# A change to a kernel

A Trainium2 kernel in raw Bass. Each change is traced through the code before it is run; then its result is given, and at the end why.

## The inputs

From the reference program:

~~~python
kernel_name = 'mk_recurrent_d1_jaxref_r4_d7a39b'
~~~

The reference program's inputs, by name, type and shape:

~~~text
L0_attn_hidden_states: float32 [4, 1024, 512]
L0_attn_w_qkvz: float32 [6144, 512]
L0_attn_w_ba: float32 [32, 512]
L0_attn_conv_w: float32 [4096, 4]
L0_attn_dt_bias: float32 [16]
L0_attn_A_log: float32 [16]
L0_attn_norm_weight: float32 [128]
L0_attn_w_out: float32 [512, 2048]
L0_ffn_w_router: float32 [512]
L0_ffn_b_router: float32 []
L0_ffn_norm1_w: float32 [512]
L0_ffn_wv: float32 [512, 512]
L0_ffn_bv: float32 [512]
L0_ffn_wo: float32 [512, 512]
L0_ffn_norm2_w: float32 [512]
L0_ffn_w_gate: float32 [512, 1408]
L0_ffn_w_up: float32 [512, 1408]
L0_ffn_w_down: float32 [1408, 512]
~~~

## The kernel

This version passes the check below. Parts that the changes do not touch are left out, as marked.

~~~python
from contextlib import ExitStack
import numpy as np
import concourse.bass as bass
from concourse import mybir
ALU = mybir.AluOpType
ACT = mybir.ActivationFunctionType
F32 = mybir.dt.float32
F16 = mybir.dt.float16
P = 128
BATCH, T, D = 4, 1024, 512
KT = D // P
FF = 1408
FT = FF // P
NUM_K, NUM_V, TAPS = 8, 16, 4
REP = NUM_V // NUM_K
GROUPS = 2
GK, GV = NUM_K // GROUPS, NUM_V // GROUPS
ROWS_K = 2 * P + 2 * REP * P
GROWS = GK * ROWS_K
HALO = TAPS - 1
W_SPANS = {"k": (0, GK * P), "q": (GK * P, 2 * GK * P), "v": (2 * GK * P, (2 * GK + GV) * P), "z": ((2 * GK + GV) * P, GROWS)}
PADT = T + HALO
TILE = 256
CPT = TILE // P
WIN = TILE + HALO
FTILE = 512
UNITS_F = BATCH * T // FTILE
HEADS = 4
KPB = HEADS // REP
NB = GV // HEADS
TPB, CPB = T // TILE, T // P
PASSES = GROUPS * BATCH
TILES, CHUNKS = PASSES * TPB, PASSES * CPB
UNITS, UPB = CHUNKS * NB, CPB * NB
HALF_TILES, HALF_CHUNKS = TILES // GROUPS, CHUNKS // GROUPS
LEVELS = 7
# ... lines 37 to 44 left out
C_ID, C_GT, C_ONE, C_LE = range(4)
N_CONST = 4
M_LT, M_LE, M_ID, M_NEG, M_L0T, M_L0, M_EVEN = range(7)
N_MASK = M_EVEN + (LEVELS - 1) // 2
def constants():
# ... lines 50 to 59 left out
    for lv in range(LEVELS):
# ... lines 61 to 63 left out
        keep = (np.eye(P) - off) / SCALED
        if lv == 0:
            m[:, M_L0], m[:, M_L0T] = keep, keep.T
# ... lines 67 to 83 stand in the diff
        mhalf = sb("mhalf", [P, NJ])
        xn, h = sb("xn", [P, 2, NJ, D]), sb("h", [P, 2, NJ, D])
        junk, junk2, junk3 = (sb(n, [P, D], F16) for n in ("junk", "junk2", "junk3"))
        stats, mv = sb("stats", [P, NJ, 6]), sb("mv", [P, NJ, 2])
        rstd, ssq, r1 = sb("rstd", [P, NJ]), sb("ssq", [P, NJ]), sb("r1", [P, NJ])
        score, routed, kept = sb("score", [P, NJ]), sb("routed", [P, 3, NJ]), sb("kept", [P, 3, NJ])
        xt = sb("xt", [P, 2, KT, FTILE])
        ssh, r2 = sb("ssh", [P, NJ]), sb("r2", [P, NJ])
        h2 = sb("h2", [P, 2, D])
# ... lines 93 to 105 stand in the diff
        zeros += [(xt_d[:, k, BATCH * PADT:], zero[:, 0:tail]) for k in range(KT)]
# ... lines 107 to 128 stand in the diff
            dve.tensor_copy(cbias[:], bank[6][:]).then_inc(s["cb_sb"], 1)
        def pool_layernorm(pool, u):
            pool.wait_ge(s["mvs"], NJ * (u + 1))
            if u:
                pool.wait_ge(s["xnd"], NJ * u)
            pool.tensor_scalar(rstd[:], mv[:, :, 1], LN_EPS, None, ALU.add).then_inc(s["var"], 1)
            pool.wait_ge(s["var"], u + 1)
            pool.tensor_tensor(rstd[:], rstd[:], mhalf[:], ALU.pow).then_inc(s["rst"], 1)
# ... lines 137 to 139 left out
            pool.tensor_scalar(r1[:], ssq[:], 1.0 / D, RMS_EPS, ALU.mult, ALU.add).then_inc(s["r1a"], 1)
            pool.wait_ge(s["r1a"], u + 1)
            pool.tensor_tensor(r1[:], r1[:], mhalf[:], ALU.pow).then_inc(s["r1d"], 1)
        def pool_offset(pool, u, j):
            pool.wait_ge(s["xnd"], NJ * u + j + 1)
            if u == 0 and j == 0:
                pool.wait_ge(s["cb_sb"], 1)
            if u >= 2:
                pool.wait_ge(s["selw"], NJ * (u - 2) + j + 1)
            pool.tensor_tensor(h[:, u % 2, j, :], xn[:, u % 2, j, :], cbias[:], ALU.add).then_inc(s["xc"], 1)
        def pool_rms(pool, u, j):
# ... lines 151 to 154 left out
            pool.tensor_scalar(r2[:, j:j + 1], ssh[:, j:j + 1], 1.0 / D, RMS_EPS, ALU.mult, ALU.add).then_inc(s["r2a"], 1)
            pool.wait_ge(s["r2a"], n + 1)
            pool.tensor_tensor(r2[:, j:j + 1], r2[:, j:j + 1], mhalf[:, 0:1], ALU.pow).then_inc(s["r2d"], 1)
        def dve_stats(dve, u):
# ... lines 159 to 166 left out
            for j in range(NJ):
                dve.wait_ge(s["stat"], NJ * u + j + 1)
                dve.bn_aggr(mv[:, j, :], stats[:, j, :]).then_inc(s["mvs"], 1)
        def dve_normalise(dve, u):
            dve.wait_ge(s["rst"], u + 1)
            for j in range(NJ):
                rows = xn[:, u % 2, j, :]
                dve.tensor_scalar(rows, rows, mv[:, j, 0:1], rstd[:, j:j + 1], ALU.subtract, ALU.mult).then_inc(s["xnd"], 1)
        def dve_router(dve, u):
            if u == 0:
                dve.wait_ge(s["r_in"], 16 * len(route))
            for j in range(NJ):
                n, rows = NJ * u + j, xn[:, u % 2, j, :]
# ... lines 180 to 186 left out
                dve.tensor_tensor_reduce(junk[:], rows, rows, 1.0, 0.0, ALU.mult, ALU.add, ssq[:, j:j + 1]).then_inc(s["sqd"], 1)
                dve.tensor_tensor_reduce(junk2[:], rows, wr_sb[:], 1.0, 0.0, ALU.mult, ALU.add, score[:, j:j + 1]).then_inc(s["scr"], 1)
            dve.wait_ge(s["scr"], NJ * (u + 1))
            if u >= 3:
                dve.wait_ge(s["selw"], NJ * (u - 2))
            dve.tensor_scalar(routed[:, u % 3], score[:], br_sb[:, 0:1], 0.0, ALU.add, ALU.is_gt).then_inc(s["rtd"], 1)
            dve.wait_ge(s["rtd"], u + 1)
            dve.tensor_scalar(kept[:, u % 3], routed[:, u % 3], -1.0, 1.0, ALU.mult, ALU.add).then_inc(s["kpt"], 1)
# ... lines 195 to 201 stand in the diff
            for k in range(KT):
                i = pe.transpose(bank[0][:, k * P:(k + 1) * P], xn[:, u % 2, j, k * P:(k + 1) * P], ident[:])
            i.then_inc(s["trx"], 1)
        def act_columns(act, u, j):
            if u >= 2 and j == 0:
                act.wait_ge(s["a_ps"], NJ * (u - 1))
                act.wait_ge(s["xt_out"], 16 * (u - 1))
            act.wait_ge(s["trx"], NJ * u + j + 1)
            act.activation(xt[:, u % 2, :, j * P:(j + 1) * P], bank[0][:].rearrange("p (k c) -> p k c", k=KT), ACT.Copy).then_inc(s["xtd"], 1)
        def pe_attn(pe, u, j):
            n = NJ * u + j
            pe.wait_ge(s["xtd"], n + 1)
            if n == 0:
                pe.wait_ge(s["wvo_sb"], KT)
                pe.wait_ge(s["cb_sb"], 1)
            if n >= 2:
                pe.wait_ge(s["h_sb"], n - 1)
            if u >= 2 and j == 0:
                pe.wait_ge(s["selw"], NJ * (u - 1))
# ... lines 221 to 223 left out
        def dve_attn(dve, u, j):
# ... lines 225 to 228 left out
            rows = h[:, u % 2, j, :]
            dve.scalar_tensor_tensor(out=rows, in0=bank[6 + j % 2][:], scalar=r1[:, j:j + 1], in1=rows, op0=ALU.mult, op1=ALU.add).then_inc(s["h_sb"], 1)
# ... lines 231 to 238 left out
        def dve_norm2(dve, u, j):
            n = NJ * u + j
            dve.wait_ge(s["r2d"], n + 1)
            if n >= 2:
                dve.wait_ge(s["trh"], n - 1)
            dve.tensor_scalar(h2[:, j % 2, :], h[:, u % 2, j, :], r2[:, j:j + 1], None, ALU.mult).then_inc(s["h2s"], 1)
# ... lines 245 to 259 left out
        def dve_keep(dve, u, j):
            n = NJ * u + j
            rows, keep = xn[:, u % 2, j, :], h[:, u % 2, j, :]
# ... lines 263 to 285 left out
        def act_gate(act, u, f):
# ... lines 287 to 290 left out
            elif u:
                act.wait_ge(s["hid_sb"], FT * u)
            act.activation(gate[:, f % 2, :], bank[2 + f % 2][:], ACT.Silu).then_inc(s["g_act"], 1)
        def dve_hidden(dve, u, f):
            n = FT * u + f
            dve.wait_ge(s["u_ps"], n + 1)
            dve.wait_ge(s["g_act"], n + 1)
            if u and f == 0:
                dve.wait_ge(s["d_ps"], NJ * u)
            dve.tensor_tensor(hid[:, f, :], bank[4 + f % 2][:], gate[:, f % 2, :], ALU.mult).then_inc(s["hid_sb"], 1)
        def pe_down(pe, u, j):
            n = NJ * u + j
            if n == 0:
                pe.wait_ge(s["d_in"], 16)
            if n >= 2:
                pe.wait_ge(s["selw"], n - 1)
            if j == 0:
                pe.wait_ge(s["h_sb"], NJ * min(u + 2, UNITS_F))
                pe.wait_ge(s["hid_sb"], FT * (u + 1))
            for f in range(FT):
                i = pe.matmul(bank[6 + j % 2][:], hid[:, f, j * P:(j + 1) * P], wd_sb[:, f, :], start=(f == 0), stop=(f == FT - 1))
            i.then_inc(s["d_ps"], 1)
        def dve_select(dve, u, j):
            n = NJ * u + j
            if n >= 2:
                dve.wait_ge(s[f"g_out{j % 2}"], 16 * (n // 2))
            dve.wait_ge(s["hk"], n + 1)
            dve.wait_ge(s["d_ps"], n + 1)
            dve.scalar_tensor_tensor(out=sel[:, j % 2, :], in0=bank[6 + j % 2][:], scalar=routed[:, u % 3, j:j + 1], in1=h[:, u % 2, j, :],
                                     op0=ALU.mult, op1=ALU.add).then_inc(s["selw"], 1)
# ... lines 321 to 342 stand in the diff
                def load(u):
                    for j in range(NJ):
                        sp.dma_start(xn[:, u % 2, j, :], x[u * FTILE + j * P:u * FTILE + (j + 1) * P, :]).then_inc(s[f"x_in{j}"], 16)
                def columns_out(u):
# ... lines 347 to 368 stand in the diff
                for u in range(1, UNITS_F + 1):
                    if u < UNITS_F:
                        columns_out(u)
# ... lines 372 to 385 stand in the diff
                pool.memset(zero[:], 0.0).then_inc(s["z_set"], 1)
                pool.wait_ge(s["h_set"], 1)
                pool_layernorm(pool, 0)
                for u in range(UNITS_F):
                    for j in range(NJ):
                        pool_offset(pool, u, j)
                    for j in range(NJ):
                        pool_rms(pool, u, j)
                    if u + 1 < UNITS_F:
                        pool_layernorm(pool, u + 1)
            @block.vector
            def _(dve):
                dve_spread_bias(dve)
                for (kind, *i), u in order:
                    if kind == "stats":
                        dve_stats(dve, u)
                    elif kind == "normalise":
                        dve_normalise(dve, u)
                    elif kind == "router":
                        dve_router(dve, u)
                        if u == 0:
# ... lines 407 to 414 stand in the diff
                        dve_hidden(dve, u, *i)
                    elif kind == "down":
                        dve_select(dve, u, *i)
            @block.scalar
            def _(act):
                act_merge_weights(act)
                for (kind, *i), u in order:
                    if kind == "columns":
                        act_columns(act, u, *i)
                    elif kind == "attn":
                        act_squares(act, u, *i)
                    elif kind == "gate":
                        act_gate(act, u, *i)
                    elif kind == "down":
                        act_select(act, u, *i)
            @block.tensor
            def _(pe):
                pe_merge_weights(pe)
                for (kind, *i), u in order:
                    if kind == "columns":
                        pe_columns(pe, u, *i)
                    elif kind == "attn":
                        pe_attn(pe, u, *i)
                    elif kind == "back":
                        pe_back(pe, u, *i)
                    elif kind == "gate":
# ... lines 441 to 448 stand in the diff
EXP, SILU = {"decay", "gate", "gates"}, {"silu", "z"}
SHORT = {"level", "merge", "error", "first", "second", "third"}
def planned(lanes, takes, after, due):
    place = {node: (lane, i) for lane, nodes in lanes.items() for i, node in enumerate(nodes)}
    users, missing, ready = {}, {}, {}
    for node, (lane, i) in place.items():
        before = [a for a in after(*node) if a in place] + ([lanes[lane][i - 1]] if i else [])
# ... lines 456 to 458 left out
    engines = ("pe", "act", "dve", "pool")
    order, open_, free = ({e: [] for e in engines} for _ in range(3))
# ... lines 461 to 467 left out
    while left:
        when, engine = min((max(free[e], min(ready[a] for a in open_[e])), e) for e in engines if open_[e])
# ... lines 470 to 489 left out
        for b in users.get(node, ()):
# ... lines 491 to 493 left out
            if not missing[b]:
                open_[b[0]].append(b)
    return order
# ... lines 497 to 518 stand in the diff
        ktok = sb("ktok", [P, 2, CPT, GK, P])
        vtok, zs = sb("vtok", [P, 2, CPT, GV, P]), sb("zs", [P, 2, CPT, GV, P])
        tsq = sb("tsq", [P, GK, P], F16)
        ba = sb("ba", [P, CPT, GK, 2, REP])
        beta, gdec = sb("beta", [P, 2, CPT, GV]), sb("gdec", [P, 2, CPT, GV])
        rnk, rnq = sb("rnk", [P, 2, CPT, GK]), sb("rnq", [P, 2, CPT, GK])
        bneg, ypos, yneg, ratio, ratio2 = (sb(n, [P, CPT, GV]) for n in ("bneg", "ypos", "yneg", "ratio", "ratio2"))
        gex = sb("gex", [P, 2, 3, GV])
        ngam, gamq, bend = sb("ngam", [P, 2, GV]), sb("gamq", [P, 2, GV]), sb("bend", [P, 2, GV])
        xnt = sb("xnt", [P, GV, P])
        xrow, grow, prow = sb("xrow", [P, D]), sb("grow", [P, D]), sb("prow", [P, D])
        pout, yout = prow, grow
        gm, kqm, gam = sb("gm", [P, HEADS, P]), sb("kqm", [P, 2 * KPB, P]), sb("gam", [P, HEADS, P])
        ltm, pt = sb("ltm", [P, HEADS, P]), sb("pt", [P, PIPE, HEADS, P])
        lth, ltl = sb("lth", [P, 2, HEADS, P], F16), sb("ltl", [P, 2, HEADS, P], F16)
        xyinv = sb("xyinv", [P, 2, 2, HEADS, P], F16)
        wlev = sb("wlev", [P, LEVELS - 1, HEADS, P], F16)
        errh, errl = (sb(n, [P, HEADS, P], F16) for n in ("errh", "errl"))
# ... lines 537 to 539 left out
        reps, tq = sb("reps", [P, HEADS, P]), sb("tq", [P, 2, HEADS, P])
        osq = sb("osq", [P, HEADS, P], F16)
        state = sb("state", [P, GV, P])
# ... lines 543 to 552 stand in the diff
            *(f"{n}{p}" for p in range(2) for n in ("y1_sb", "w_ps", "w_sb", "xy_ps", "xy_sb", "er_ps", "c1_ps", "c1_sb", "c2_ps", "c2_sb", "c3_ps", "yf_sb")),
            "eh_sb", "el_sb",
            "ks_ps", "qs_ps", "r_sb", "t_sb", "e_ps", "e_sb", "su_ps", "s_sb", "o_ps", "o_sb", "xf_sb", "sn_sb", "rm1_sb", "rm_sb", "xn_sb",
# ... lines 556 to 590 stand in the diff
                sp.wait_ge(s["wo_in"], 16 * g)
            sp.dma_start(wot[:], w_out[g * GV * P:(g + 1) * GV * P, :].rearrange("(h p) d -> p h d", p=P)).then_inc(s["wo_in"], 16)
        def act_rates(act):
            act.wait_ge(s["small_in"], SMALL)
            act.activation(neg_a[:], neg_a[:], ACT.Exp).then_inc(s["nega"], 1)
        def dve_rates(dve):
            dve.wait_ge(s["small_in"], SMALL)
            dve.wait_ge(s["nega"], 1)
            dve.tensor_scalar(neg_a[:], neg_a[:], -1.0, None, ALU.mult).then_inc(s["nega"], 1)
            dve.wait_ge(s["nega"], 2)
        def group(q):
            return q // HALF_TILES
        def last_prod(kind):
            return max(i for i, p in enumerate(prods) if p[0] == kind)
# ... lines 605 to 610 left out
        NP, NF = len(prods), len(feats)
# ... lines 612 to 615 left out
        N_GATE = SERIES + 12
        UPT = CPT * NB
# ... lines 618 to 756 left out
            act.activation(kt[:, q % 2, :, cc * P:(cc + 1) * P], quad(tile_bank("back", cc)), ACT.Copy).then_inc(s["kt_sb"], 1)
# ... lines 758 to 797 left out
        def dve_gates(dve, q, part):
            par, done = q % 2, [q * N_GATE + (3 if part else 0)]
# ... lines 800 to 805 left out
            if part == 0:
                dve.wait_ge(s["ba_sb"], (q + 1) * CPT)
# ... lines 808 to 825 left out
            for i in range(SERIES - 2, 0, -1):
                link(dve.scalar_tensor_tensor(out=gd, in0=gd, scalar=1.0 / (2 * i + 1), in1=ratio2[:], op0=ALU.add, op1=ALU.mult))
            link(dve.scalar_tensor_tensor(out=gd, in0=gd, scalar=1.0, in1=ratio[:], op0=ALU.add, op1=ALU.mult))
            link(dve.tensor_scalar(ypos[:], ypos[:], 0.0, None, ALU.max))
            link(dve.scalar_tensor_tensor(out=gd, in0=gd, scalar=2.0, in1=ypos[:], op0=ALU.mult, op1=ALU.add))
# ... lines 831 to 841 stand in the diff
        def unit_heads(m):
            return slice(m * HEADS, (m + 1) * HEADS)
        ident16 = mask[:, M_ID, :]
# ... lines 845 to 852 left out
        def act_gate(act, c):
# ... lines 854 to 857 left out
            act.activation(gex[:, c % 2].rearrange("p a h -> p (a h)"), b_a[:, 0:3 * GV], ACT.Exp).then_inc(s["gc_sb"], 1)
        def dve_gate(dve, c):
# ... lines 860 to 868 left out
            dve.tensor_tensor(gamq[:, p].rearrange("p (k r) -> p k r", r=REP), gex[:, p, 0].rearrange("p (k r) -> p k r", r=REP),
                              rnq[:, tile % 2, cc].unsqueeze(2).broadcast_to([P, GK, REP]), ALU.mult).then_inc(s["gs_sb"], 1)
# ... lines 871 to 885 left out
            pe.wait_ge(s["silu"], tile * N_SILU + 2)
# ... lines 887 to 961 left out
        def each_head(pe, dst, lhsT, rhs, done=None, start=True, stop=True, cols=P):
# ... lines 963 to 966 left out
        def pe_level(pe, n, lv):
# ... lines 968 to 974 left out
            if lv == 1:
                pe.wait_ge(s[f"w_sb{p}"], LEVELS * u + 1)
# ... lines 977 to 986 left out
        def dve_level(dve, n, lv):
            p, u = n % 2, n // 2
            dve.wait_ge(s[f"w_ps{p}"], LEVELS * u + lv + 1)
# ... lines 990 to 997 left out
            dve.tensor_tensor(wlev[:, lv - 1].rearrange("p h (b t s) -> p h b t s", t=2, s=z)[:, :, :, 0, :],
                              b_inv[p][:, 0:HEADS * P // 2].rearrange("p (h b s) -> p h b s", h=HEADS, s=z),
                              even_mask(lv).unsqueeze(1).broadcast_to([P, HEADS, P // (2 * z), z]), ALU.mult).then_inc(s[f"w_sb{p}"], 1)
        def pe_merge(pe, n, lv):
            p, u, half = n % 2, n // 2, HEADS * P // 2
# ... lines 1003 to 1008 stand in the diff
        def act_merge(act, n, lv):
            p, u, z = n % 2, n // 2, 1 << lv
            act.wait_ge(s[f"xy_ps{p}"], N_MERGE * u + lv)
            whole = xyinv[:, p, 0]
            dst = bass.AP(whole.tensor, whole.offset, [list(whole.ap[0]), [HEADS * P + z, 2], [P, HEADS], [2 * z, P // (2 * z)], [1, z]])
            act.activation(dst, b_inv[p][:].rearrange("p (a h b s) -> p a h b s", a=2, h=HEADS, s=z), ACT.Copy).then_inc(s[f"xy_sb{p}"], 1)
# ... lines 1015 to 1156 left out
            pool.wait_ge(s["zs_sb"], (tile + 1) * CPT * NB)
# ... lines 1158 to 1184 left out
        def act_turn(act, n):
# ... lines 1186 to 1189 left out
            act.activation(xnt[:, unit_heads(m)], quad(b_o), ACT.Identity, scale=nw[:, 0:1]).then_inc(s["xt_sb"], 1)
        def pe_out(pe, c, h):
            if h == 0:
                pe.wait_ge(s["xt_sb"], NB * (c + 1))
                if c % HALF_CHUNKS == 0:
                    pe.wait_ge(s["wo_in"], 16 * (c // HALF_CHUNKS + 1))
# ... lines 1196 to 1198 left out
        def dve_out(dve, c):
            dve.wait_ge(s["out_ps"], c + 1)
            if c < HALF_CHUNKS:
                if c:
                    dve.wait_ge(s["stored"], 16 * c)
                dve.tensor_copy(pout[:], b_o[:]).then_inc(s["po_sb"], 1)
                return
            dve.wait_ge(s["rows_in"], 48 * (c - HALF_CHUNKS + 1))
            dve.tensor_tensor(pout[:], b_o[:], prow[:], ALU.add).then_inc(s["po_sb"], 1)
        def pool_out(pool, c):
            if c < HALF_CHUNKS:
                return
            pool.wait_ge(s["po_sb"], c + 1)
            pool.tensor_tensor(yout[:], pout[:], grow[:], ALU.mult).then_inc(s["yg_sb"], 1)
            pool.wait_ge(s["yg_sb"], c - HALF_CHUNKS + 1)
            pool.tensor_tensor(yout[:], yout[:], xrow[:], ALU.add).then_inc(s["yo_sb"], 1)
        def rows(c):
# ... lines 1216 to 1221 stand in the diff
            if c < HALF_CHUNKS:
                sp.wait_ge(s["po_sb"], c + 1)
                sp.dma_start(part_d[rows(c), :], pout[:]).then_inc(s["stored"], 16)
            else:
                sp.wait_ge(s["yo_sb"], c - HALF_CHUNKS + 1)
                sp.dma_start(out[rows(c), :], yout[:]).then_inc(s["stored"], 16)
        unit_lanes, tile_lanes = {}, {}
        def lane(name, nodes):
            unit_lanes[name] = list(nodes)
        units, chunks, tiles = range(UNITS), range(CHUNKS), range(TILES)
        levels = [(kind, lv) for lv in range(1, LEVELS) for kind in ("level", "merge")]
        for p in range(2):
# ... lines 1234 to 1270 left out
        def after(engine, kind, *i):
# ... lines 1272 to 1280 left out
            last = (n - 1) * UPT - 1
            if at == ("act", "lead"):
                what, h = feats[i[1]]
                first = {"k": [("pe", "keys", n - 1, CPT - 1)], "q": [("pe", "query", last), ("pe", "scores", last), ("pe", "queries", n - 2, CPT - 1)],
# ... lines 1285 to 1389 left out
        def due(engine, kind, *i):
# ... lines 1391 to 1397 left out
            if engine == "act" and kind in ("keys", "queries", "back", "values", "lead", "silu", "ba", "z", "gates") or kind in ("product", "keys", "queries", "back", "values", "conv", "gates", "knorm", "qnorm"):
# ... lines 1399 to 1413 left out
                first = fills.index(("back", CPT - 1)) + 1
# ... lines 1415 to 1420 left out
            return n + 2.0 * (k + (0.5 if engine != "pe" else 0.0)) / len(CHAIN)
        order = planned(unit_lanes, takes, after, due)
# ... lines 1423 to 1432 stand in the diff
                    if r == 0 and q + 2 < TILES:
                        load_tile(sp, q + 2)
                    if c == HALF_CHUNKS - 2 * CPT:
                        load_products(sp, 1, "kq")
                    if c == HALF_CHUNKS - 2 * CPT + 1:
                        load_products(sp, 1, "vz")
                    if c == HALF_CHUNKS:
                        load_out(sp, 1)
                    if c >= HALF_CHUNKS:
                        load_rows(sp, c)
                    store(sp, c)
                sp.wait_ge(s["stored"], 16 * CHUNKS)
            @block.tensor
            def _(pe):
# ... lines 1447 to 1490 left out
            def _(act):
                act_rates(act)
                for kind, *i in order["act"]:
                    if kind == "lead":
                        act_lead(act, *i)
                    elif kind == "ba":
                        act_ba(act, *i)
                    elif kind == "z":
                        act_z(act, *i)
                    elif kind == "silu":
                        act_silu(act, *i)
                    elif kind == "keys":
                        act_keys(act, *i)
                    elif kind == "back":
                        act_back(act, *i)
                    elif kind == "queries":
                        act_queries(act, *i)
                    elif kind == "values":
                        act_values(act, *i)
                    elif kind == "gates":
                        act_gates(act, *i)
                    elif kind == "gate":
                        act_gate(act, *i)
                    elif kind == "decay":
                        act_decay(act, *i)
                    elif kind == "high":
                        act_high(act, *i)
                    elif kind == "merge":
                        act_merge(act, *i)
                    elif kind == "error":
                        act_error(act, *i)
                    elif kind == "first":
                        act_first(act, *i)
                    elif kind == "query":
                        act_query(act, *i)
                    elif kind == "eps":
                        act_eps(act, *i)
                    elif kind == "norm":
                        act_squares(act, *i)
                    elif kind == "turn":
# ... lines 1531 to 1536 stand in the diff
                        dve_conv(dve, *i)
                    elif kind == "keys":
                        dve_keys(dve, *i)
                    elif kind == "gates":
                        dve_gates(dve, *i)
                    elif kind == "gate":
                        dve_gate(dve, *i)
                    elif kind == "scores":
                        dve_scores(dve, *i)
                    elif kind == "lower":
                        dve_lower(dve, *i)
                    elif kind == "attend":
                        dve_attend(dve, *i)
                    elif kind == "start":
                        dve_start(dve, *i)
                    elif kind == "level":
                        dve_level(dve, *i)
                    elif kind == "error":
                        dve_error(dve, *i)
                    elif kind == "second":
                        dve_second(dve, *i)
                    elif kind == "third":
                        dve_third(dve, *i)
                    elif kind == "recall":
                        dve_recall(dve, *i)
                    elif kind == "learn":
                        dve_learn(dve, *i)
                    elif kind == "answer":
                        dve_answer(dve, *i)
                    elif kind == "out":
# ... lines 1567 to 1572 stand in the diff
                    elif kind == "keys":
                        pool_keys(pool, *i)
                    elif kind == "qnorm":
                        pool_query_norms(pool, *i)
                    elif kind == "decay":
                        pool_decay(pool, *i)
                    elif kind == "unit":
                        pool_unit(pool, *i)
                    elif kind == "low":
                        pool_low(pool, *i)
                    elif kind == "kend":
                        pool_kend(pool, *i)
                    elif kind == "gated":
                        pool_gate_out(pool, *i)
                    elif kind == "norm":
                        pool_rms(pool, *i)
                    elif kind == "out":
                        pool_out(pool, *i)
def program(nc, x, cst, masks, w_qkvz, w_ba, conv_w, dt_bias, a_log, norm_weight, w_out,
            w_router, b_router, norm1_w, wvt, bv, wo, norm2_w, w_gate, w_up, w_down, out):
    xt_d = nc.dram_tensor("xt_scratch", (P, KT, BATCH * PADT + WIN), F32, kind="Internal").ap()
    g_d = nc.dram_tensor("g_scratch", (BATCH * T, D), F32, kind="Internal").ap()
# ... lines 1595 to 1602 stand in the diff
    import concourse.bacc as bacc
    from concourse.bass_utils import run_bass_kernel_spmd
    nc = bacc.Bacc("TRN2", target_bir_lowering=False, num_devices=1)
    arrays, args = {}, []
    def give(name, a):
        a = np.ascontiguousarray(a)
        arrays[name] = a
        args.append(nc.dram_tensor(name, a.shape, mybir.dt.from_np(a.dtype), kind="ExternalInput").ap())
# ... lines 1611 to 1613 left out
    for name in _INS:
        a = np.asarray(inputs["L0_attn_" + name])
        if name == "w_qkvz":
            rows = a.reshape(GROUPS, GK, ROWS_K, D)
# ... lines 1618 to 1626 left out
        elif name in ("norm1_w", "norm2_w", "bv"):
# ... lines 1628 to 1631 left out
    args.append(nc.dram_tensor("out", (BATCH * T, D), F32, kind="ExternalOutput").ap())
# ... lines 1633 to 1635 left out
~~~

## The check

Each version is built for the chip and then run in the instruction-level simulator with its race detector on. The run must end, and the outputs must be finite and agree with the reference within bounds. A version can fail by a data race, a semaphore race, a deadlock, NaN or inf, wrong values, a read of memory that it has not written, or a refusal by the build. The simulator fills memory that was never written with NaN and refuses most reads of bytes that still belong to an earlier tile. The race detector takes semaphore waits and drains, with what follows from them, as order. Queue order serves between TensorE's matmuls and transposes, except in the row-tile case below; on another engine it does not order a compute instruction's write after an earlier compute instruction's read, whatever the distance. It also counts as data races, when nothing orders them, two engines on one PSUM bank and 32-partition quadrant, reads included; two matmuls from different row tiles of one tiling mode into one bank and quadrant; and two Pool instructions in which different Q7 cores both read or both write the same 16 partitions, the cores being counted from each operand's start partition. A wait on an engine's compute instruction covers its earlier compute instructions. Most reads of SBUF or PSUM bytes last written under another tensor's name are refused, padding included.

## Change 1, to the kernel above

~~~diff
--- before.py
+++ after.py
@@ -67,17 +67,43 @@
         else:
             even[:, lv - 1] = keep.reshape(P, -1, 2, s)[:, :, 0].reshape(P, P // 2)
     return c, m
-def feed_forward(nc, bank, x, cst, w_router, b_router, norm1_w, wvt, bv, wo, norm2_w, w_gate, w_up, w_down, xt_d, g_d):
+def resident(nc, ctx):
+    shapes = {"con": ([P, N_CONST, P], F32), "mask": ([P, N_MASK, P], F16), "nw": ([P, 1], F32), "wt": ([P, KT, GROWS], F32), "xtile": ([P, 2, KT, WIN], F32),
+              "wba": ([P, KT, GROUPS, 4 * GK], F32), "taps": ([P, GROUPS, 4 * GK, TAPS], F32), "dtb": ([P, GROUPS, GV], F32), "neg_a": ([P, GROUPS, GV], F32)}
+    r = {name: ctx.enter_context(nc.sbuf_tensor(name, shape, dtype)) for name, (shape, dtype) in shapes.items()}
+    for name in ("c_in", "wk_in", "wq_in", "wv_in", "wz_in", "wba_in", "small_in", "x_in0", "x_in1", "g_out0", "g_out1"):
+        r[name] = ctx.enter_context(nc.semaphore("a_" + name))
+    return r
+def load_constants(sp, r, cst, masks, norm_weight):
+    sp.dma_start(r["con"][:], cst).then_inc(r["c_in"], 16)
+    sp.dma_start(r["mask"][:], masks).then_inc(r["c_in"], 16)
+    sp.dma_start(r["nw"][:], norm_weight.rearrange("(p a) -> p a", a=1)).then_inc(r["c_in"], 16)
+def load_small(sp, r, conv_w, dt_bias, a_log, w_ba):
+    for g in range(GROUPS):
+        for lo, hi, base, width in ((0, GK, NUM_K * P, GK * P), (GK, 2 * GK, 0, GK * P), (2 * GK, 4 * GK, 2 * NUM_K * P, GV * P)):
+            sp.dma_start(r["taps"][:, g, lo:hi, :], conv_w[g * width + base:(g + 1) * width + base, :].rearrange("(h p) t -> p h t", p=P)).then_inc(r["small_in"], 16)
+    for dst, src in ((r["dtb"], dt_bias), (r["neg_a"], a_log)):
+        sp.dma_start(dst[:].rearrange("p g h -> p (g h)"), src.partition_broadcast(P)).then_inc(r["small_in"], 16)
+    sp.dma_start(r["wba"][:].rearrange("p k g c -> p k (g c)"), w_ba.rearrange("(k p) n -> p k n", p=P)).then_inc(r["wba_in"], 16)
+def load_weights(sp, r, w_qkvz, g, kind):
+    lo, hi = W_SPANS[kind]
+    sp.dma_start(r["wt"][:, :, lo:hi], w_qkvz[:, g * GROWS + lo:g * GROWS + hi].rearrange("(k p) n -> p k n", p=P)).then_inc(r[f"w{kind}_in"], 16)
+def load_columns(sp, r, xt_d, q):
+    b, i = divmod(q % HALF_TILES, TPB)
+    sp.dma_start(r["xtile"][:, q % 2], xt_d[:, :, b * PADT + i * TILE:b * PADT + i * TILE + WIN]).then_inc(r[f"x_in{q % 2}"], 16)
+def feed_forward(nc, bank, r, x, cst, masks, w_qkvz, w_ba, conv_w, dt_bias, a_log, norm_weight,
+                 w_router, b_router, norm1_w, wvt, bv, wo, norm2_w, w_gate, w_up, w_down, xt_d, g_d):
     with ExitStack() as ctx:
         def sb(name, shape, dtype=F32):
             return ctx.enter_context(nc.sbuf_tensor(name, shape, dtype))
         def sem(name):
             return ctx.enter_context(nc.semaphore(name))
         NJ = FTILE // P
-        ident, zero = sb("f_ident", [P, P]), sb("f_zero", [P, D])
-        wvt_sb, wo_sb, bvb = sb("wvt_sb", [P, KT, D]), sb("wo_sb", [P, KT, D]), sb("bvb", [P, KT, P])
+        ident, zero = r["con"][:, C_ID, :], sb("f_zero", [P, D])
+        bvb = sb("bvb", [P, KT, P])
         wvo, cbias = sb("wvo", [P, KT, D]), sb("cbias", [P, D])
-        wg_sb, wu_sb = sb("wg_sb", [P, KT, FF]), sb("wu_sb", [P, KT, FF])
+        both = r["wt"][:].rearrange("p k n -> p (k n)")
+        wg_sb, wu_sb = (both[:, i * KT * FF:(i + 1) * KT * FF].rearrange("p (k f) -> p k f", k=KT) for i in range(2))
         wd_sb = sb("wd_sb", [P, FT, D])
         wr_sb, br_sb = sb("wr_sb", [P, D]), sb("br_sb", [P, 1])
         n1_sb, n2_sb, bv_sb = sb("n1_sb", [P, KT]), sb("n2_sb", [P, KT]), sb("bv_sb", [P, KT])
@@ -93,13 +119,14 @@
         h2t = sb("h2t", [P, 2, KT, FTILE])
         gate = sb("gate", [P, 2, FTILE])
         hid = sb("hid", [P, FT, FTILE])
+        wvt_sb, wo_sb = hid[:, 0:KT, :], hid[:, KT:2 * KT, :]
         sel = sb("sel", [P, 2, D])
-        names = ["c_in", "r_in", "w_in", "g_in", "d_in", "z_set", "z_out", "h_set", "bvb", "wvo_ps", "wvo_sb", "cb_ps", "cb_sb",
+        names = ["c_in", "r_in", *(f"w_in{e}" for e in range(KT)), "g_in", "d_in", "z_set", "z_out", "h_set", "bvb", "wvo_ps", "wvo_sb", "cb_ps", "cb_sb",
                  "x_in0", "x_in1", "x_in2", "x_in3", "stat", "mvs", "var", "rst", "xnd", "sqd", "scr", "r1a", "r1d", "rtd", "kpt", "xc",
                  "trx", "xtd", "xt_out", "a_ps", "h_sb", "sq_sb", "r2a", "r2d", "h2s", "trh", "h2td", "xk", "hk",
-                 "g_ps", "u_ps", "g_act", "hid_sb", "d_ps", "selw", "g_done", "g_out0", "g_out1"]
+                 "g_ps", "u_ps", "g_act", "hid_sb", "d_ps", "selw", "g_done"]
         s = {n: sem("f_" + n) for n in names}
-        first, last = s[names[0]].num, s[names[-1]].num
+        s.update({n: r[n] for n in ("g_out0", "g_out1")})
         kp = lambda a: a.rearrange("(k p) n -> p k n", p=P)
         tail = xt_d.shape[2] - BATCH * PADT
         zeros = [(xt_d[:, :, b * PADT:b * PADT + HALO], zero[:, 0:KT * HALO].rearrange("p (k c) -> p k c", k=KT)) for b in range(BATCH)]
@@ -107,22 +134,23 @@
         small = [(n1_sb[:], norm1_w), (n2_sb[:], norm2_w), (bv_sb[:], bv)]
         route = [(wr_sb[:], w_router.partition_broadcast(P)), (br_sb[:], b_router.partition_broadcast(P))]
         def pe_merge_weights(pe):
-            pe.wait_ge(s["w_in"], 32)
-            for k in range(KT):
-                for e in range(KT):
+            for e in range(KT):
+                pe.wait_ge(s[f"w_in{e}"], 32)
+                for k in range(KT):
                     i = pe.matmul(bank[2 + k][:], wvt_sb[:, e, k * P:(k + 1) * P], wo_sb[:, e, :], start=(e == 0), stop=(e == KT - 1))
-                i.then_inc(s["wvo_ps"], 1)
+                    if e == KT - 1:
+                        i.then_inc(s["wvo_ps"], 1)
             pe.wait_ge(s["bvb"], 1)
             for e in range(KT):
                 i = pe.matmul(bank[6][:], bvb[:, e, :], wo_sb[:, e, :], start=(e == 0), stop=(e == KT - 1))
             i.then_inc(s["cb_ps"], 1)
         def act_merge_weights(act):
-            act.wait_ge(s["c_in"], 16 * (1 + len(small)))
+            act.wait_ge(s["c_in"], 16 * len(small))
             for k in range(KT):
                 act.wait_ge(s["wvo_ps"], k + 1)
                 act.activation(wvo[:, k, :], bank[2 + k][:], ACT.Identity, scale=n1_sb[:, k:k + 1]).then_inc(s["wvo_sb"], 1)
         def dve_spread_bias(dve):
-            dve.wait_ge(s["c_in"], 16 * (1 + len(small)))
+            dve.wait_ge(s["c_in"], 16 * len(small))
             dve.tensor_copy(bvb[:], bv_sb[:].unsqueeze(2).broadcast_to([P, KT, P])).then_inc(s["bvb"], 1)
         def dve_bias(dve):
             dve.wait_ge(s["cb_ps"], 1)
@@ -195,7 +223,7 @@
         def pe_columns(pe, u, j):
             n = NJ * u + j
             if n == 0:
-                pe.wait_ge(s["c_in"], 16 * (1 + len(small)))
+                pe.wait_ge(r["c_in"], 48)
             pe.wait_ge(s["xnd"], n + 1)
             if n:
                 pe.wait_ge(s["xtd"], n)
@@ -321,22 +349,20 @@
         def act_select(act, u, j):
             act.wait_ge(s["selw"], NJ * u + j + 1)
             act.activation(sel[:, j % 2, :], sel[:, j % 2, :], ACT.Silu).then_inc(s["g_done"], 1)
-        front = [("columns", 0), ("columns", 1), ("attn", 0), ("columns", 2), ("attn", 1), ("columns", 3), ("back", 0), ("attn", 2), ("back", 1), ("attn", 3),
-                 ("back", 2), ("back", 3)]
-        order = [(step, 0) for step in (("stats",), ("normalise",), ("router",))]
+        front = ["gate", "gate", ("columns", 0), ("columns", 1), "gate", ("attn", 0), ("scale", 0), ("columns", 2), "gate", "gate", ("back", 0), ("attn", 1), ("scale", 1),
+                 ("columns", 3), "gate", "gate", ("back", 1), ("attn", 2), ("scale", 2), "gate", "gate", ("back", 2), ("attn", 3), ("scale", 3), "gate", "gate", ("back", 3)]
+        assert front.count("gate") == FT
+        opening = [("stats",), ("normalise",), ("router",)]
+        order = [(step, 0) for step in opening]
         for u in range(UNITS_F + 1):
-            lists = []
-            if u < UNITS_F:
-                lists.append([(step, u) for step in front])
-            if u:
-                lists.append([(("gate", f), u - 1) for f in range(FT)])
-            order += merged(*lists)
-            lists = []
-            if u:
-                lists.append([(("down", j), u - 1) for j in range(NJ)])
-            if u + 1 < UNITS_F:
-                lists.append([(step, u + 1) for step in (("stats",), ("normalise",), ("router",))])
-            order += merged(*lists)
+            f = 0
+            for step in front:
+                if step != "gate" and u < UNITS_F:
+                    order.append((step, u))
+                elif step == "gate" and u:
+                    order.append((("gate", f), u - 1))
+                    f += 1
+            order += merged([(("down", j), u - 1) for j in range(NJ)] if u else [], [(step, u + 1) for step in opening] if u + 1 < UNITS_F else [])
         with nc.Block() as block:
             @block.sync
             def _(sp):
@@ -347,22 +373,26 @@
                     sp.wait_ge(s["xtd"], NJ * (u + 1))
                     at = u * FTILE // T * PADT + HALO + u * FTILE % T
                     sp.dma_start(xt_d[:, :, at:at + FTILE], xt[:, u % 2]).then_inc(s["xt_out"], 16)
+                for e in range(KT):
+                    sp.dma_start(wvt_sb[:, e, :], wvt[e * P:(e + 1) * P, :]).then_inc(s[f"w_in{e}"], 16)
+                    sp.dma_start(wo_sb[:, e, :], wo[e * P:(e + 1) * P, :]).then_inc(s[f"w_in{e}"], 16)
+                    if e == 0:
+                        for dst, src in small:
+                            sp.dma_start(dst, src).then_inc(s["c_in"], 16)
                 load(0)
-                sp.dma_start(ident[:], cst[:, C_ID, :]).then_inc(s["c_in"], 16)
-                for dst, src in small:
-                    sp.dma_start(dst, src).then_inc(s["c_in"], 16)
+                load_constants(sp, r, cst, masks, norm_weight)
                 for dst, src in route:
                     sp.dma_start(dst, src).then_inc(s["r_in"], 16)
-                sp.dma_start(wvt_sb[:], kp(wvt)).then_inc(s["w_in"], 16)
-                sp.dma_start(wo_sb[:], kp(wo)).then_inc(s["w_in"], 16)
-                sp.wait_ge(s["w_in"], 32)
+                for e in range(KT):
+                    sp.wait_ge(s[f"w_in{e}"], 32)
+                sp.wait_ge(s["x_in3"], 16)
                 sp.dma_start(wg_sb[:], kp(w_gate)).then_inc(s["g_in"], 16)
                 sp.dma_start(wu_sb[:], kp(w_up)).then_inc(s["g_in"], 16)
                 load(1)
                 sp.wait_ge(s["g_in"], 32)
                 sp.dma_start(wd_sb[:], kp(w_down)).then_inc(s["d_in"], 16)
                 columns_out(0)
-                sp.wait_ge(s["d_in"], 16)
+                load_small(sp, r, conv_w, dt_bias, a_log, w_ba)
                 sp.wait_ge(s["z_set"], 1)
                 for dst, src in zeros:
                     sp.dma_start(dst, src).then_inc(s["z_out"], 16)
@@ -372,14 +402,18 @@
                     if u + 1 < UNITS_F:
                         sp.wait_ge(s["hk"], NJ * u)
                         load(u + 1)
+                    if u == UNITS_F:
+                        sp.wait_ge(s["z_out"], 16 * len(zeros))
+                        sp.wait_ge(s["xt_out"], 16 * UNITS_F)
+                        for q in range(2):
+                            load_columns(sp, r, xt_d, q)
+                        sp.wait_ge(s["u_ps"], FT * UNITS_F)
+                        for kind in "kqvz":
+                            load_weights(sp, r, w_qkvz, 0, kind)
                     for j in range(NJ):
                         sp.wait_ge(s["g_done"], NJ * (u - 1) + j + 1)
                         row = (u - 1) * FTILE + j * P
                         sp.dma_start(g_d[row:row + P, :], sel[:, j % 2, :]).then_inc(s[f"g_out{j % 2}"], 16)
-                sp.wait_ge(s["z_out"], 16 * len(zeros))
-                sp.wait_ge(s["xt_out"], 16 * UNITS_F)
-                for p in range(2):
-                    sp.wait_ge(s[f"g_out{p}"], 8 * NJ * UNITS_F)
             @block.gpsimd
             def _(pool):
                 pool.memset(mhalf[:], -0.5).then_inc(s["h_set"], 1)
@@ -407,8 +441,9 @@
                             dve_bias(dve)
                     elif kind == "attn":
                         dve_attn(dve, u, *i)
+                    elif kind == "scale":
+                        dve_norm2(dve, u, *i)
                     elif kind == "back":
-                        dve_norm2(dve, u, *i)
                         dve_back(dve, u, *i)
                         dve_keep(dve, u, *i)
                     elif kind == "gate":
@@ -441,8 +476,6 @@
                         pe_gate_up(pe, u, *i)
                     elif kind == "down":
                         pe_down(pe, u, *i)
-        nc.gpsimd.sem_clear(range(first, last + 1))
-        nc.all_engine_barrier()
 LAG = {"pe": 0.25, "act": 0.06, "dve": 0.06, "pool": 0.06}
 TO_PE, TO_POOL = 0.10, 0.05
 TABLE, SWITCH = 1.28, 0.06
@@ -497,22 +530,16 @@
 def merged(*lists):
     at = [((i + 0.5) / len(steps), n, step) for n, steps in enumerate(lists) for i, step in enumerate(steps)]
     return [step for _, _, step in sorted(at, key=lambda x: x[:2])]
-def attention(nc, bank, x, cst, masks, w_qkvz, w_ba, conv_w, dt_bias, a_log, norm_weight, w_out, xt_d, g_d, part_d, out):
+def attention(nc, bank, r, x, w_qkvz, w_out, xt_d, g_d, part_d, out):
     with ExitStack() as ctx:
         def sb(name, shape, dtype=F32):
             return ctx.enter_context(nc.sbuf_tensor(name, shape, dtype))
         def sem(name):
             return ctx.enter_context(nc.semaphore(name))
-        con, mask = sb("con", [P, N_CONST, P]), sb("mask", [P, N_MASK, P], F16)
+        con, mask, nw, wt, xtile, wba, taps, dtb, neg_a = (r[n] for n in ("con", "mask", "nw", "wt", "xtile", "wba", "taps", "dtb", "neg_a"))
         ident, le, gt, ones = (con[:, i, :] for i in (C_ID, C_LE, C_GT, C_ONE))
-        wt = sb("wt", [P, KT, GROWS])
-        wba = sb("wba", [P, KT, GROUPS, 4 * GK])
         wot = sb("wot", [P, GV, D])
-        taps = sb("taps", [P, GROUPS, 4 * GK, TAPS])
-        dtb, neg_a = sb("dtb", [P, GROUPS, GV]), sb("neg_a", [P, GROUPS, GV])
-        nw = sb("nw", [P, 1])
         mhalf = sb("mhalf2", [P, 16])
-        xtile = sb("xtile", [P, 2, KT, WIN])
         kraw = sb("kraw", [P, GK, TILE])
         vraw = sb("vraw", [P, GV, TILE])
         qt, kt = sb("qt", [P, 2, GK, TILE]), sb("kt", [P, 2, GK, TILE])
@@ -543,10 +570,10 @@
         ssq, rms = sb("ssq2", [P, HEADS]), sb("rms", [P, HEADS])
         b_o, b_a, b_i0, b_i1, b_s0, b_s1 = bank[2:]
         b_inv = (b_i0, b_i1)
-        c_in, c_set = sem("c_in"), sem("c_set")
+        c_set = sem("c_set")
         names = [
-            "wk_in", "wq_in", "wv_in", "wz_in", "wba_in", "wo_in", "small_in", "nega",
-            "x_in0", "x_in1", "pj_ps", "lead", "cv1", "cv2", "cv", "ba_sb", "zs_sb", "silu",
+            "wo_in", "nega",
+            "pj_ps", "lead", "cv1", "cv2", "cv", "ba_sb", "zs_sb", "silu",
             "kx_ps", "kss", "krw_sb", "rk1", "rk", "ktok_sb", "kb_ps", "kt_sb", "qx_ps", "qss", "rq1", "rq", "vx_ps", "v_sb", "gt_sb", "gt_exp",
             "gc_ps", "gc_sb", "gs_sb", "rows_in", "out_ps", "po_sb", "yg_sb", "yo_sb", "stored",
             "gm_sb", "kq_ps", "kq_sb", "gam_ps", "gam_sb", "lt_sb", "lti_sb", "lth_sb", "ltl_sb", "pt_sb", "kend_sb",
@@ -556,35 +583,18 @@
             "xt_ps", "xt_sb",
         ]
         s = {n: sem("a_" + n) for n in names}
-        with nc.Block() as block:
-            @block.sync
-            def _(sp):
-                sp.dma_start(con[:], cst).then_inc(c_in, 16)
-                sp.dma_start(mask[:], masks).then_inc(c_in, 16)
-                sp.dma_start(nw[:], norm_weight.rearrange("(p a) -> p a", a=1)).then_inc(c_in, 16)
-                sp.wait_ge(c_in, 48)
-            @block.vector
-            def _(dve):
-                dve.memset(mhalf[:], -0.5).then_inc(c_set, 1)
-                dve.wait_ge(c_in, 48)
-                for lv in range(LEVELS - 1):
-                    dve.tensor_copy(wlev[:, lv], mask[:, M_ID, :].unsqueeze(1).broadcast_to([P, HEADS, P])).then_inc(c_set, 1)
-                dve.wait_ge(c_set, LEVELS)
-        def load_small(sp):
-            for g in range(GROUPS):
-                for lo, hi, base, width in ((0, GK, NUM_K * P, GK * P), (GK, 2 * GK, 0, GK * P), (2 * GK, 4 * GK, 2 * NUM_K * P, GV * P)):
-                    sp.dma_start(taps[:, g, lo:hi, :], conv_w[g * width + base:(g + 1) * width + base, :].rearrange("(h p) t -> p h t", p=P)).then_inc(s["small_in"], 16)
-            for dst, src in ((dtb, dt_bias), (neg_a, a_log)):
-                sp.dma_start(dst[:].rearrange("p g h -> p (g h)"), src.partition_broadcast(P)).then_inc(s["small_in"], 16)
-            sp.dma_start(wba[:].rearrange("p k g c -> p k (g c)"), w_ba.rearrange("(k p) n -> p k n", p=P)).then_inc(s["wba_in"], 16)
+        s.update({n: r[n] for n in ("wk_in", "wq_in", "wv_in", "wz_in", "wba_in", "small_in", "x_in0", "x_in1", "g_out0", "g_out1")})
+        def dve_constants(dve):
+            dve.memset(mhalf[:], -0.5).then_inc(c_set, 1)
+            for lv in range(LEVELS - 1):
+                dve.tensor_copy(wlev[:, lv], mask[:, M_ID, :].unsqueeze(1).broadcast_to([P, HEADS, P])).then_inc(c_set, 1)
+            dve.wait_ge(c_set, LEVELS)
         SMALL = 16 * (3 * GROUPS + 2)
         def load_products(sp, g, kinds):
             for kind in kinds:
-                lo, hi = W_SPANS[kind]
-                if g:
-                    sp.wait_ge(s["pj_ps"], (g * HALF_TILES - 1) * NP + last_prod(kind) + 1)
-                    sp.wait_ge(s[f"w{kind}_in"], 16 * g)
-                sp.dma_start(wt[:, :, lo:hi], w_qkvz[:, g * GROWS + lo:g * GROWS + hi].rearrange("(k p) n -> p k n", p=P)).then_inc(s[f"w{kind}_in"], 16)
+                sp.wait_ge(s["pj_ps"], (g * HALF_TILES - 1) * NP + last_prod(kind) + 1)
+                sp.wait_ge(s[f"w{kind}_in"], 16 * g)
+                load_weights(sp, r, w_qkvz, g, kind)
         def load_out(sp, g):
             if g:
                 sp.wait_ge(s["out_ps"], g * HALF_CHUNKS)
@@ -831,11 +841,9 @@
             link(dve.tensor_tensor(gd, gd, per_head(neg_a[:, group(q)]), ALU.mult))
             assert done[0] == (q + 1) * N_GATE
         def load_tile(sp, q):
-            par, (b, i) = q % 2, divmod(q % HALF_TILES, TPB)
-            if q >= 2:
-                sp.wait_ge(s["pj_ps"], (q - 1) * NP)
-                sp.wait_ge(s[f"x_in{par}"], 16 * (q // 2))
-            sp.dma_start(xtile[:, par], xt_d[:, :, b * PADT + i * TILE:b * PADT + i * TILE + WIN]).then_inc(s[f"x_in{par}"], 16)
+            sp.wait_ge(s["pj_ps"], (q - 1) * NP)
+            sp.wait_ge(s[f"x_in{q % 2}"], 16 * (q // 2))
+            load_columns(sp, r, xt_d, q)
         def where(n):
             c, m = divmod(n, NB)
             return c, m, c // CPT, c % CPT
@@ -1003,6 +1011,8 @@
             pe.wait_ge(s[f"w_sb{p}"], LEVELS * u + lv + 1)
             if lv == 1:
                 pe.wait_ge(s[f"y1_sb{p}"], u + 1)
+            if n == 0 and lv == 1:
+                pe.wait_ge(c_set, LEVELS)
             w = wlev[:, lv - 1]
             each_head(pe, b_inv[p][:, 0:half], lambda h: xyinv[:, p, 1, h], lambda h: blocks(w[:, h], lv, 0), cols=P // 2)
             each_head(pe, b_inv[p][:, half:], lambda h: w[:, h], lambda h: blocks(xyinv[:, p, 1, h], lv, 1), f"xy_ps{p}", cols=P // 2)
@@ -1216,6 +1226,9 @@
             return slice(c % HALF_CHUNKS * P, c % HALF_CHUNKS * P + P)
         def load_rows(sp, c):
             sp.wait_ge(s["stored"], 16 * c)
+            if c == HALF_CHUNKS:
+                for p in range(2):
+                    sp.wait_ge(s[f"g_out{p}"], 8 * CHUNKS // GROUPS)
             for dst, src in ((prow, part_d), (grow, g_d), (xrow, x)):
                 sp.dma_start(dst[:], src[rows(c), :]).then_inc(s["rows_in"], 16)
         def store(sp, c):
@@ -1423,10 +1436,6 @@
         with nc.Block() as block:
             @block.sync
             def _(sp):
-                load_tile(sp, 0)
-                load_small(sp)
-                load_products(sp, 0, "kqvz")
-                load_tile(sp, 1)
                 load_out(sp, 0)
                 for c in range(CHUNKS):
                     q, r = divmod(c, CPT)
@@ -1531,6 +1540,7 @@
                         act_turn(act, *i)
             @block.vector
             def _(dve):
+                dve_constants(dve)
                 dve_rates(dve)
                 for kind, *i in order["dve"]:
                     if kind == "conv":
@@ -1567,6 +1577,7 @@
                         dve_out(dve, *i)
             @block.gpsimd
             def _(pool):
+                pool.wait_ge(c_set, LEVELS)
                 for kind, *i in order["pool"]:
                     if kind == "knorm":
                         pool_key_norms(pool, *i)
@@ -1595,8 +1606,10 @@
     part_d = nc.dram_tensor("part_scratch", (BATCH * T, D), F32, kind="Internal").ap()
     with ExitStack() as ctx:
         bank = [ctx.enter_context(nc.psum_tensor(f"bank{i}", [P, 512], F32)) for i in range(8)]
-        feed_forward(nc, bank, x, cst, w_router, b_router, norm1_w, wvt, bv, wo, norm2_w, w_gate, w_up, w_down, xt_d, g_d)
-        attention(nc, bank, x, cst, masks, w_qkvz, w_ba, conv_w, dt_bias, a_log, norm_weight, w_out, xt_d, g_d, part_d, out)
+        r = resident(nc, ctx)
+        feed_forward(nc, bank, r, x, cst, masks, w_qkvz, w_ba, conv_w, dt_bias, a_log, norm_weight,
+                     w_router, b_router, norm1_w, wvt, bv, wo, norm2_w, w_gate, w_up, w_down, xt_d, g_d)
+        attention(nc, bank, r, x, w_qkvz, w_out, xt_d, g_d, part_d, out)
 _INS = ["w_qkvz", "w_ba", "conv_w", "dt_bias", "A_log", "norm_weight", "w_out"]
 _FFN = ["w_router", "b_router", "norm1_w", "wv", "bv", "wo", "norm2_w", "w_gate", "w_up", "w_down"]
 def kernel(**inputs):
~~~

### Trace

**1. Diff, hunk by hunk.**
- `resident`: con, mask, nw, wt, xtile, wba, taps, dtb, neg_a and eleven `a_` semaphores are allocated before both phases. New helpers `load_*`.
- FF buffers: `ident` is a slice of con, `wg_sb`/`wu_sb` are views of wt, `wvt_sb`/`wo_sb` are views of hid. Semaphores `w_in0..3`; `g_out0/1` come from `r`.
- Merge matmuls run e-outer; `c_in` targets become 48.
- `front`/`order` are rewritten, with a new "scale" step for `dve_norm2`.
- FF sync: new load order, and attention's first loads are issued at `u == UNITS_F`. The closing waits, including those on `g_out`, go.
- `sem_clear` and `all_engine_barrier` go.
- Attention: the first Block goes, replaced by `dve_constants`. Waits on `c_set` are added for PE and Pool. `load_rows` waits on `g_out` at c = 32.

**2. Views of wt and hid.** wt has 4·3072 = 12288 elements per partition and the two FFN matrices take 2·4·1408 = 11264, so the views fit. wt is overwritten after `sp.wait_ge(s["u_ps"], FT * UNITS_F)`, the last up projection; PE completion covers the earlier reads. hid has 11 rows and the views use 0..7. The first `dve_hidden` follows `dve.wait_ge(s["cb_ps"], 1)` on DVE, and `cb_ps` is incremented by the last matmul that reads `wo_sb`. Both overlays keep one tensor name, and these reuses are ordered by the waits.

**3. Merge matmuls.** At e=0 the wait is `w_in0` ≥ 32 (two DMAs), then start=True in banks 2, 3, 4, 5. At e=3 each stop matmul increments `wvo_ps`, giving 1..4. Four groups are open at once, but in four different banks, so no `first_mm` clears another's bits. Three small DMAs give `c_in` 48, matching the new target.

**4. ident and the constants.** `pe.wait_ge(r["c_in"], 48)` covers con, mask and nw. `dve_constants` reads mask with no wait of its own. Is that ordered? DVE in FF waits on attention outputs of PE, which PE issued after that wait; the chain runs through `xtd` and `a_ps`. DVE's read therefore follows the loads.

**5. The new order.** `front` holds 11 "gate" entries: 2+1+2+2+2+2 = 11 = FT. For u=0 gates are skipped; for u=8 only gates run. DVE scale 0 waits on `r2d`, which needs Pool rms, which follows attn 0. Scale 2 waits `trh` ≥ 1 (back 0, already issued on PE); scale 3 waits 2 (back 1, before attn 2). In unit 1, scale 0 has n=4 and waits for 3. No cycle appears. Down of unit u−1 still comes after the whole front of u, so banks 6 and 7 keep their `h_sb` and `selw` waits.

**6. Prefetch.** `xt_out` reaches 16·8 = 128: one call for u=0 plus seven in the loop. The wait for that and for `z_out` precedes `load_columns(0)` and `(1)`. xtile is resident. Inside the sync function `q, r = divmod(c, CPT)` shadows `r` locally only; `load_tile` and `load_products` are separate closures. DRAM `g_d`: 32 stores, 16 per parity, 256 each; `8 * CHUNKS // GROUPS` = 8·64/2 = 256. That DRAM read is covered.

**7. SBUF sum.** Resident: 2048 + 2304 + 4 + 49152 + 8288 + 512 + 512 + 128 = 62948 B. FF private up to sel: zero 2048, bvb 2048, wvo 8192, cbias 2048, wd 22528, wr 2048, xn 16384, h 16384, junks 3072, xt 16384, h2 4096, h2t 16384, gate 4096, hid 22528, about 470 for small ones: about 138.7 KB. sel adds 4096, so FF ends near 142.8 KB private and 205.8 KB in all, below about 208 KiB by about 7 KB.

**8. What the removed `g_out` waits protected.** `sel` is the source of the `g_d` stores. For n = 30 and 31 (u=7, j=2 and 3) SP issues `sp.dma_start(g_d[...], sel[:, j % 2, :]).then_inc(s[f"g_out{j % 2}"], 16)` and the sync function ends. `dve_select` for n=31 waits only for 16·15 = 240, so the last store of each parity is waited on by nobody in FF. The ExitStack then releases sel. The next printed wait on `g_out` is in `load_rows` at c = 32, on SP, half-way through attention.

**9. Are sel's bytes reused before that?** sel sits at about 138.7..142.8 KB past the resident block if space is handed out in order. Attention private up to `state`: wot 16384, mhalf2 64, kraw/vraw 12288, qt/kt 16384, ktok 8192, vtok/zs 32768, tsq 1024, small ones about 1216, xnt 4096, three rows 6144, gm/kqm/gam 6144, ltm 2048, pt 4096 with PIPE 2, lth/ltl 4096, xyinv 4096, wlev 6144, errh/errl 2048, reps/tq 6144, osq 1024, state 4096: about 138.5 KB plus the tensors in the three lines left out before `reps`. Those lines hold further tensors, and the limit allows about 11.5 KB. Any amount from a few hundred bytes up puts state, osq or tq over sel. These are written in the first units, far before c = 32.

**10. Is the DMA read ordered against that write by something else?** The Block's end can join engines, yet a DMA runs on its own rings and its full semaphore count says it is finished; the Trainium skill's DMA page gives completion by semaphore as the only order. An engine barrier after issue says nothing about sel having been read. The last two stores take about 2 µs and `state` is probably written later in time, but no wait expresses that. So a DMA read of sel and an engine write to the same bytes stay unordered.

**11. Semaphore numbers.** `f_` semaphores are released when FF's stack closes, with nonzero values (`f_c_in` 48). Without `sem_clear`, does an `a_` semaphore get such a number? The allocator is not visible, and about 52 + 11 + 95 names may fit without reuse. If numbers are reused, `c_set` could already stand above LEVELS and waits pass early, giving unordered accesses. It is a second risk, undecided.

**12. Weighing.** The schedule, counts, views and space hold. The loss of the final `g_out` waits while sel's bytes go to attention tensors is unordered on every schedule, given in-order placement. The forecast is a data race reported on SBUF between the last `g_d` store's read and an attention write.

Verdict before the run: it fails with a data race (chance of passing: 24 in 100).

### Result

The version failed with a data race.

~~~text
RaceCondition: Single-core race (core 0)
WRITE(state) without proper synchronization with prior op READ(sel) that updates a_g_out1 to 256, but this WRITE only waited on a_g_out1 >= 240. The prior op is SDMA packets on HWDGE queue of SP (qSPDynamicHW) engines 0,1,2,3,4,5,6,7,8,9,10,11,12,13,14,15 (#113 on engine 0).
Prior Instruction I-221 :  SP DMACopy wait:S[f_g_done]>=32 out=[dt.float32@g_scratch_set+2031616:[[512, 128], [1, 512]]] in=[dt.float32@sel_set+512:[[1024, 128], [1, 512]]] queue=qSPDynamicHW mode=Copy oob_is_err=True cce_op=AluOpType.bypass single_packet=False ant_dge_precooked=True  update:S[a_g_out1]+=16
Current Instruction I-42687 : DVE TensorCopy wait:S[a_su_ps]>=1 out=[dt.float32@state_set:[[1024, 128], [1, 512]]] in=[dt.float32@bank6_set:[[512, 128], [1, 512]]]  update:S[a_s_sb]++1
~~~

## Trying a fix

Steps 8 to 10 found this fault. The prior op is the n=31 store, reading `sel` and raising `a_g_out1` to 256; the current DVE copy into `state` is covered only to 240. Parity 0 has the same gap, so both counts are awaited before `sel` is released.

~~~diff
--- before.py
+++ after.py
@@ -415,4 +415,6 @@
                         row = (u - 1) * FTILE + j * P
                         sp.dma_start(g_d[row:row + P, :], sel[:, j % 2, :]).then_inc(s[f"g_out{j % 2}"], 16)
+                for p in range(2):
+                    sp.wait_ge(s[f"g_out{p}"], 8 * NJ * UNITS_F)
             @block.gpsimd
             def _(pool):
~~~

Each parity receives 16 stores, so both waits reach 8 * 4 * 8 = 256 and cannot hang. They stand at the end of SP's function, before the block joins the engines, so every attention write follows both reads of `sel`. The prefetched loads keep their place in SP's order. The later wait in `load_rows` becomes redundant. Space is unchanged. The remaining risk is a fault hidden later in attention, or reused semaphore numbers; reaching the `state` write speaks against the latter. Chance of passing: 88 in 100.

The patched version passed the check.

The run confirms that waiting for both `g_out` counts at the end of the feed-forward block closes the reported race and that no second fault showed; the patched version was not run on a chip. It cures the fault. It gives up the overlap of the last two `g_d` stores with the start of attention; the early loads and the shared buffers stay. Holding only the first writers of `sel`'s old bytes would be narrower, but their full set rests on left-out lines.

## Why change 1 failed

The rule is that an engine's write must be ordered after a DMA's read of the same bytes, and waiting for the DMA's semaphore in full, by that engine or through a chain of waits, gives that order; the message names the missing count, and the Trainium skill's DMA page names the completion semaphore. In the passing kernel, SP waited for both parities' full counts before the feed-forward block ended, with `all_engine_barrier` behind it. On a chip the order is likewise not guaranteed. The store would probably finish long before `state` is written, so actual damage is unclear (not run).

The trace in hindsight. The right cause was reached, and steps 8 to 10, which decided it, hold. Recounts hold: 62948 B resident, 138496 B of listed attention tensors and 8·64/2 = 256. Step 11's "95 names" was marked approximate; the printed names, with `c_set`, give 90, so 52 + 11 + 90 = 153. Step 7's small feed-forward tensors add up to 388 B as printed, not about 470, which changes nothing in its conclusion. Step 9 rested on a guessed `PIPE` of 2, the left-out tensors and in-order placement; the message confirms the overlap with `state`. Step 11's second risk, numbers reused without `sem_clear`, is unchanged in the patched version, which passed, so the check found no fault there.

To carry over. When a change removes end-of-phase DMA waits, check for each store's source tile that every later write to its bytes, under whatever tensor name, is ordered after that store's read, for instance by a wait for the store's full semaphore count; a wait that protects the DRAM destination much later does not cover the SBUF source.
